# Embedding look-up: the one-hot rows of each feature are built by the Vector and Scalar engines together

A Trainium2 kernel in raw Bass, reviewed for correctness before it was run.

## The reference

~~~python
import numpy as np
import jax
import jax.numpy as jnp
def _softmax(x, axis=-1):
    return jax.nn.softmax(x, axis=axis)
def _gelu(x):
    return jax.nn.gelu(x, approximate=True)
def _silu(x):
    return jax.nn.silu(x)
def _sigmoid(x):
    return jax.nn.sigmoid(x)
def _layernorm(x, axis=-1, eps=1e-05):
    m = jnp.mean(x, axis=axis, keepdims=True)
    v = jnp.var(x, axis=axis, keepdims=True)
    return (x - m) / jnp.sqrt(v + eps)
def _scatter_add(tgt, idx, src, axis=0):
    return tgt.at[idx].add(src)
def _segment_sum(src, seg, n):
    return jax.ops.segment_sum(src, seg, n)
kernel_name = 'mk_dlrm_tower_d1_rec_r8_ae8f63'
def setup_inputs(seed: int=0):
    np.random.seed(seed)
    _w = jnp.asarray
    def _rec_inputs():
        import jax
        import jax.numpy as jnp
        _tk = jax.random.key(seed)
        dense_ctx = jax.random.normal(jax.random.fold_in(_tk, 190), (512, 16), jnp.float32)
        ids = jnp.stack([jax.random.randint(jax.random.fold_in(_tk, 200 + f), (512,), 0, v, jnp.int32) for f, v in enumerate([1000, 125000, 12500, 1000, 12500, 1250, 1000, 12500, 1250, 1000, 1250, 1250, 12500, 12500, 1000, 12500, 1250, 1000, 1250, 12500, 1000, 1000, 12500, 1000, 1000, 1000, 1000])], axis=1)
        tbl_0 = 0.05 * jax.random.normal(jax.random.fold_in(_tk, 500 + 0), (1000, 128), jnp.float32)
        tbl_1 = 0.05 * jax.random.normal(jax.random.fold_in(_tk, 500 + 1), (125000, 128), jnp.float32)
        tbl_2 = 0.05 * jax.random.normal(jax.random.fold_in(_tk, 500 + 2), (12500, 128), jnp.float32)
        tbl_3 = 0.05 * jax.random.normal(jax.random.fold_in(_tk, 500 + 3), (1000, 128), jnp.float32)
        tbl_4 = 0.05 * jax.random.normal(jax.random.fold_in(_tk, 500 + 4), (12500, 128), jnp.float32)
        tbl_5 = 0.05 * jax.random.normal(jax.random.fold_in(_tk, 500 + 5), (1250, 128), jnp.float32)
        tbl_6 = 0.05 * jax.random.normal(jax.random.fold_in(_tk, 500 + 6), (1000, 128), jnp.float32)
        tbl_7 = 0.05 * jax.random.normal(jax.random.fold_in(_tk, 500 + 7), (12500, 128), jnp.float32)
        tbl_8 = 0.05 * jax.random.normal(jax.random.fold_in(_tk, 500 + 8), (1250, 128), jnp.float32)
        tbl_9 = 0.05 * jax.random.normal(jax.random.fold_in(_tk, 500 + 9), (1000, 128), jnp.float32)
        tbl_10 = 0.05 * jax.random.normal(jax.random.fold_in(_tk, 500 + 10), (1250, 128), jnp.float32)
        tbl_11 = 0.05 * jax.random.normal(jax.random.fold_in(_tk, 500 + 11), (1250, 128), jnp.float32)
        tbl_12 = 0.05 * jax.random.normal(jax.random.fold_in(_tk, 500 + 12), (12500, 128), jnp.float32)
        tbl_13 = 0.05 * jax.random.normal(jax.random.fold_in(_tk, 500 + 13), (12500, 128), jnp.float32)
        tbl_14 = 0.05 * jax.random.normal(jax.random.fold_in(_tk, 500 + 14), (1000, 128), jnp.float32)
        tbl_15 = 0.05 * jax.random.normal(jax.random.fold_in(_tk, 500 + 15), (12500, 128), jnp.float32)
        tbl_16 = 0.05 * jax.random.normal(jax.random.fold_in(_tk, 500 + 16), (1250, 128), jnp.float32)
        tbl_17 = 0.05 * jax.random.normal(jax.random.fold_in(_tk, 500 + 17), (1000, 128), jnp.float32)
        tbl_18 = 0.05 * jax.random.normal(jax.random.fold_in(_tk, 500 + 18), (1250, 128), jnp.float32)
        tbl_19 = 0.05 * jax.random.normal(jax.random.fold_in(_tk, 500 + 19), (12500, 128), jnp.float32)
        tbl_20 = 0.05 * jax.random.normal(jax.random.fold_in(_tk, 500 + 20), (1000, 128), jnp.float32)
        tbl_21 = 0.05 * jax.random.normal(jax.random.fold_in(_tk, 500 + 21), (1000, 128), jnp.float32)
        tbl_22 = 0.05 * jax.random.normal(jax.random.fold_in(_tk, 500 + 22), (12500, 128), jnp.float32)
        tbl_23 = 0.05 * jax.random.normal(jax.random.fold_in(_tk, 500 + 23), (1000, 128), jnp.float32)
        tbl_24 = 0.05 * jax.random.normal(jax.random.fold_in(_tk, 500 + 24), (1000, 128), jnp.float32)
        tbl_25 = 0.05 * jax.random.normal(jax.random.fold_in(_tk, 500 + 25), (1000, 128), jnp.float32)
        tbl_26 = 0.05 * jax.random.normal(jax.random.fold_in(_tk, 500 + 26), (1000, 128), jnp.float32)
        _rk = jax.random.fold_in(_tk, 7)
        W_top1 = 0.0521996 * jax.random.normal(jax.random.fold_in(_tk, 801), (367, 512), jnp.float32)
        W_top2 = 0.0441942 * jax.random.normal(jax.random.fold_in(_tk, 802), (512, 256), jnp.float32)
        W_top3 = 0.0625 * jax.random.normal(jax.random.fold_in(_tk, 803), (256, 1), jnp.float32)
        b_top1 = jnp.zeros((512,), jnp.float32)
        b_top2 = jnp.zeros((256,), jnp.float32)
        return (dense_ctx, ids, tbl_0, tbl_1, tbl_2, tbl_3, tbl_4, tbl_5, tbl_6, tbl_7, tbl_8, tbl_9, tbl_10, tbl_11, tbl_12, tbl_13, tbl_14, tbl_15, tbl_16, tbl_17, tbl_18, tbl_19, tbl_20, tbl_21, tbl_22, tbl_23, tbl_24, tbl_25, tbl_26, W_top1, b_top1, W_top2, b_top2, W_top3)
    dense_ctx, ids, tbl_0, tbl_1, tbl_2, tbl_3, tbl_4, tbl_5, tbl_6, tbl_7, tbl_8, tbl_9, tbl_10, tbl_11, tbl_12, tbl_13, tbl_14, tbl_15, tbl_16, tbl_17, tbl_18, tbl_19, tbl_20, tbl_21, tbl_22, tbl_23, tbl_24, tbl_25, tbl_26, W_top1, b_top1, W_top2, b_top2, W_top3 = _rec_inputs()
    def _L0_rec_setup():
        import jax, jax.numpy as jnp
        import numpy as np
        B, F, D = (2048, 27, 128)
        _TRIL_I, _TRIL_J = np.tril_indices(F, k=-1)
        key = jax.random.key(seed)
        features = jax.random.normal(key, (B, F, D), dtype=jnp.float32)
        return {'features': features}
    _L0_rec_all = _L0_rec_setup()
    _L0_rec_in = {k: v for k, v in _L0_rec_all.items() if k in ()}
    del _L0_rec_all
    return {'dense_ctx': dense_ctx, 'ids': ids, 'tbl_0': tbl_0, 'tbl_1': tbl_1, 'tbl_2': tbl_2, 'tbl_3': tbl_3, 'tbl_4': tbl_4, 'tbl_5': tbl_5, 'tbl_6': tbl_6, 'tbl_7': tbl_7, 'tbl_8': tbl_8, 'tbl_9': tbl_9, 'tbl_10': tbl_10, 'tbl_11': tbl_11, 'tbl_12': tbl_12, 'tbl_13': tbl_13, 'tbl_14': tbl_14, 'tbl_15': tbl_15, 'tbl_16': tbl_16, 'tbl_17': tbl_17, 'tbl_18': tbl_18, 'tbl_19': tbl_19, 'tbl_20': tbl_20, 'tbl_21': tbl_21, 'tbl_22': tbl_22, 'tbl_23': tbl_23, 'tbl_24': tbl_24, 'tbl_25': tbl_25, 'tbl_26': tbl_26, 'W_top1': W_top1, 'b_top1': b_top1, 'W_top2': W_top2, 'b_top2': b_top2, 'W_top3': W_top3}
def reference(dense_ctx, ids, tbl_0, tbl_1, tbl_2, tbl_3, tbl_4, tbl_5, tbl_6, tbl_7, tbl_8, tbl_9, tbl_10, tbl_11, tbl_12, tbl_13, tbl_14, tbl_15, tbl_16, tbl_17, tbl_18, tbl_19, tbl_20, tbl_21, tbl_22, tbl_23, tbl_24, tbl_25, tbl_26, W_top1, b_top1, W_top2, b_top2, W_top3):
    import jax
    import jax.numpy as jnp
    def _L0_rec_ref(features):
        import jax, jax.numpy as jnp
        import numpy as np
        B, F, D = (2048, 27, 128)
        _TRIL_I, _TRIL_J = np.tril_indices(F, k=-1)
        xactions = jnp.einsum('bfd,bgd->bfg', features, features)
        activations = xactions[:, _TRIL_I, _TRIL_J]
        return activations
    e = jnp.stack([tbl_0[ids[:, 0]], tbl_1[ids[:, 1]], tbl_2[ids[:, 2]], tbl_3[ids[:, 3]], tbl_4[ids[:, 4]], tbl_5[ids[:, 5]], tbl_6[ids[:, 6]], tbl_7[ids[:, 7]], tbl_8[ids[:, 8]], tbl_9[ids[:, 9]], tbl_10[ids[:, 10]], tbl_11[ids[:, 11]], tbl_12[ids[:, 12]], tbl_13[ids[:, 13]], tbl_14[ids[:, 14]], tbl_15[ids[:, 15]], tbl_16[ids[:, 16]], tbl_17[ids[:, 17]], tbl_18[ids[:, 18]], tbl_19[ids[:, 19]], tbl_20[ids[:, 20]], tbl_21[ids[:, 21]], tbl_22[ids[:, 22]], tbl_23[ids[:, 23]], tbl_24[ids[:, 24]], tbl_25[ids[:, 25]], tbl_26[ids[:, 26]]], axis=1)
    z = _L0_rec_ref(e)
    z = z.reshape(z.shape[0], -1)
    h = jnp.concatenate([z, dense_ctx], axis=1)
    h = jnp.maximum(h @ W_top1 + b_top1, 0.0)
    h = jnp.maximum(h @ W_top2 + b_top2, 0.0)
    y = h @ W_top3
    return y
_drawn_inputs = setup_inputs
def setup_inputs(seed=0):
    import zlib
    import numpy as np
    out = dict(_drawn_inputs(seed))
    spreads = {'b_top1': (0.0, 0.1), 'b_top2': (0.0, 0.1)}
    factors = {}
    for name, (base, spread) in spreads.items():
        noise = np.random.default_rng([zlib.crc32(name.encode()), seed]).standard_normal(out[name].shape)
        drawn = base * np.exp(spread * noise) if base else spread * noise
        out[name] = jnp.asarray(drawn.astype(out[name].dtype))
    for name, factor in factors.items():
        out[name] = (out[name] * factor).astype(out[name].dtype)
    return out
~~~

## The kernel before

This version passed the check below.

~~~python
from contextlib import ExitStack
import concourse.bass as bass
from concourse import mybir
F32 = mybir.dt.float32
F32R = mybir.dt.float32r
F16 = mybir.dt.float16
I32 = mybir.dt.int32
U32 = mybir.dt.uint32
ALU = mybir.AluOpType
ACT = mybir.ActivationFunctionType
P = 128
DMA = 16
FEATURES = 27
D = 128
LOOKED = [0, 3, 6, 9, 14, 17, 20, 21, 23, 24, 25]
GATHERED = [[1, 2, 4, 5], [7, 8, 10, 11], [12, 13, 15, 16], [18, 19, 22, 26]]
FEATURE_AT = [*LOOKED, *(f for group in GATHERED for f in group)]
CHUNKS = 8
VOCAB = P * CHUNKS
N_LOOK = len(LOOKED)
N_GATHER = FEATURES - N_LOOK
GROUPS = len(GATHERED)
TILES = 4
TURNS = TILES * GROUPS
RING = 2
HIGHS = 3
FIRST_ONEHOTS = 3
ONEHOTS = 12
SIDE = FEATURES - 1
SLOTS = 32
WEIGHTS = SLOTS + SIDE
QUARTERS = 4
STEPS = 8
G_RING = 3
PARTS = [(0, 2), (2, 3), (3, 4)]
WIDEST = 2 * P
def pair_of(i):
    return i * (i - 1) // 2
def turned_by_dve(n):
    return n >= 3 * GROUPS and n % 2 == 0
def turned_before(n, dve):
    return sum(turned_by_dve(x) == dve for x in range(n))
def build(nc, dense_ctx, ids_rows, ids_look, tbl_look, tables, W_top1, b_top1, W_top2, b_top2, W_top3, y):
    batch, n_dense = dense_ctx.shape
    n_in, n_h1 = W_top1.shape
    n_h2 = W_top2.shape[1]
    pairs = pair_of(FEATURES)
    k1 = [(k, min(P, n_in - k)) for k in range(0, n_in, P)]
    m1, m2 = n_h1 // P, n_h2 // P
    half1 = m1 // 2
    parts = [(a * P, b * P) for a, b in PARTS]
    assert n_in == pairs + n_dense and m2 == 2 and m1 == 4 and batch == TILES * P
    with ExitStack() as ctx:
        def sb(name, shape, dt=F32):
            return ctx.enter_context(nc.sbuf_tensor(name, shape, dt))
        def ps(name, shape):
            return ctx.enter_context(nc.psum_tensor(name, shape, F32))
        def sem(name):
            return ctx.enter_context(nc.semaphore(name))
        ident = sb("ident", [P, P])
        ident16 = sb("ident16", [P, P], F16)
        vocab_col = sb("vocab_col", [P, CHUNKS], I32)
        vocab = sb("vocab", [P, CHUNKS])
        ids_all = sb("ids_all", [P, TILES, FEATURES], I32)
        ids_l = sb("ids_l", [N_LOOK, batch], I32)
        ids16 = sb("ids16", [N_LOOK, batch], F16)
        early = sb("early", [P, N_LOOK * CHUNKS * D])
        ids_row = sb("ids_row", [P, RING, batch], F16)
        high = sb("high", [P, HIGHS, CHUNKS, D], F32R)
        low = sb("low", [P, RING, CHUNKS, D], F32R)
        onehot = sb("onehot", [P, ONEHOTS, batch], F32R)
        X = sb("X", [P, 2, N_GATHER, D])
        ET = sb("ET", [P, batch, SLOTS])
        Z = sb("Z", [P, TILES, len(k1) * P])
        ZT = sb("ZT", [P, len(k1), batch])
        h1T = sb("h1T", [P, m1, WIDEST])
        h2T = sb("h2T", [P, m2, WIDEST])
        w1 = sb("w1", [P, len(k1), n_h1])
        w2 = sb("w2", [P, m1, n_h2])
        w3 = sb("w3", [P, m2])
        b1 = sb("b1", [P, m1])
        b2 = sb("b2", [P, m2])
        y_sb = sb("y_sb", [1, batch])
        ps_l = [ps(f"ps_l{i}", [P, 512]) for i in range(2)]
        ps_i = [ps(f"ps_i{i}", [P, 512]) for i in range(2)]
        ps_x = [ps(f"ps_x{i}", [P, 4, P]) for i in range(2)]
        ps_g = [ps(f"ps_g{i}", [P, 512]) for i in range(2)]
        tbl = early[:, 0:N_LOOK * CHUNKS * D].rearrange("v (f c d) -> v f c d", f=N_LOOK, c=CHUNKS)
        G = early[0:SIDE, 0:G_RING * SIDE * P].rearrange("j (t i p) -> j t i p", t=G_RING, i=SIDE)
        ident_zero, ident_ready, ident16_ready = sem("ident_zero"), sem("ident_ready"), sem("ident16_ready")
        numbered, vocab_ready = sem("numbered"), sem("vocab_ready")
        ids_in, look_in, ids16_ready = sem("ids_in"), sem("look_in"), sem("ids16_ready")
        ids_spread, row_ready = sem("ids_spread"), sem("row_ready")
        high_ready, low_ready = sem("high_ready"), sem("low_ready")
        tbl_in = [sem(f"tbl_in{f}") for f in range(N_LOOK)]
        onehot_ready = sem("onehot_ready")
        chunk_done, et_l = sem("chunk_done"), sem("et_l")
        edge_ready = sem("edge_ready")
        x_in = [[sem(f"x_in{b}{g}") for g in range(GROUPS)] for b in range(2)]
        turned = sem("turned")
        et_x_dve, et_x_act = sem("et_x_dve"), sem("et_x_act")
        dense_in, w1_in, w2_in, small_in = sem("dense_in"), sem("w1_in"), sem("w2_in"), sem("small_in")
        dots, g_dve, g_act = sem("dots"), sem("g_dve"), sem("g_act")
        z_laid, z_kept, z_turned, zt_kept = sem("z_laid"), sem("z_kept"), sem("z_turned"), sem("zt_kept")
        h1_done, h1_dve, h1_act = sem("h1_done"), sem("h1_dve"), sem("h1_act")
        h2_done, h2_dve, h2_act = sem("h2_done"), sem("h2_dve"), sem("h2_act")
        y_done, y_kept, y_out = sem("y_done"), sem("y_kept"), sem("y_out")
        block = ctx.enter_context(nc.Block())
        @block.sync
        def _(sp):
            sp.dma_start(ids_l[:, :], ids_look).then_inc(look_in, DMA)
            sp.dma_start(ids_all[:, :, :], ids_rows.rearrange("(t p) f -> p t f", t=TILES)).then_inc(ids_in, DMA)
            for f in range(1, N_LOOK):
                sp.dma_start(tbl[:, f, :, :].rearrange("v c d -> v (c d)"), tbl_look[f, :, :]).then_inc(tbl_in[f], DMA)
            sp.dma_start(Z[:, :, pairs:n_in], dense_ctx.rearrange("(t p) c -> p t c", t=TILES)).then_inc(dense_in, DMA)
            for c, (k, kn) in enumerate(k1):
                sp.dma_start(w1[0:kn, c, :], W_top1[k:k + kn, :]).then_inc(w1_in, DMA)
            sp.dma_start(w2[:, :, :], W_top2.rearrange("(c p) n -> p c n", p=P)).then_inc(w2_in, DMA)
            sp.wait_ge(y_kept, len(PARTS))
            sp.dma_start(y.rearrange("b o -> o b"), y_sb[:, :]).then_inc(y_out, DMA)
            sp.wait_ge(y_out, DMA)
        @block.gpsimd
        def _(pool):
            pool.memset(ident[:, :], 0.0).then_inc(ident_zero, 1)
            pool.iota(vocab_col[:, :], pattern=[[1, CHUNKS]], base=0, channel_multiplier=CHUNKS).then_inc(numbered, 1)
            pool.wait_ge(ident_zero, 1)
            pool.affine_select(out=ident[:, :], in_=ident[:, :], compare_op=ALU.not_equal, fill=1.0,
                               base=0, pattern=[[-1, P]], channel_multiplier=1).then_inc(ident_ready, 1)
            pool.wait_ge(ids_in, DMA)
            for t in range(TILES):
                at = 0
                for g, group in enumerate(GATHERED):
                    if t >= 2:
                        pool.wait_ge(turned, (t - 2) * GROUPS + g + 1)
                    for f in group:
                        pool.indirect_dma_start(
                            out=X[:, t % 2, at, :], out_offset=None, in_=tables[f][:, :],
                            in_offset=bass.IndirectOffsetOnAxis(ap=ids_all[:, t, f:f + 1].bitcast(U32), axis=0),
                        ).then_inc(x_in[t % 2][g], DMA)
                        at += 1
        @block.tensor
        def _(pe):
            def spread_ids(f):
                if f >= 2:
                    pe.wait_ge(row_ready, f - 1)
                pe.matmul(ps_i[f % 2][:, 0:batch], ident16[0:N_LOOK, f:f + 1].to_broadcast([N_LOOK, P]),
                          ids16[:, :], start=True, stop=True).then_inc(ids_spread, 1)
            def look_up(f):
                pe.wait_ge(high_ready, f + 1)
                pe.wait_ge(low_ready, f + 1)
                if f >= 2:
                    pe.wait_ge(et_l, f - 1)
                for c in range(CHUNKS):
                    at = f * CHUNKS + c
                    pe.wait_ge(onehot_ready, at + 1)
                    pe.matmul(ps_l[f % 2][:, 0:batch], high[:, f % HIGHS, c, :], onehot[:, at % ONEHOTS, :],
                              start=(c == 0), stop=False)
                    pe.matmul(ps_l[f % 2][:, 0:batch], low[:, f % RING, c, :], onehot[:, at % ONEHOTS, :],
                              start=False, stop=(c == CHUNKS - 1)).then_inc(chunk_done, 1)
            def turn(n):
                t, g = divmod(n, GROUPS)
                size = len(GATHERED[g])
                at = sum(len(x) for x in GATHERED[:g])
                pe.wait_ge(x_in[t % 2][g], (t // 2 + 1) * DMA * size)
                if n >= 2:
                    if turned_by_dve(n - 2):
                        pe.wait_ge(et_x_dve, turned_before(n - 1, True))
                    else:
                        pe.wait_ge(et_x_act, turned_before(n - 1, False))
                for x in range(size):
                    last = pe.transpose(ps_x[n % 2][:, x, :], X[:, t % 2, at + x, :], ident[:, :])
                last.then_inc(turned, 1)
            def products(t, r):
                e = t * QUARTERS + r
                if r == 0:
                    if t == 0:
                        pe.wait_ge(et_l, N_LOOK)
                        pe.wait_ge(edge_ready, 2)
                    if turned_before((t + 1) * GROUPS, True):
                        pe.wait_ge(et_x_dve, turned_before((t + 1) * GROUPS, True))
                    pe.wait_ge(et_x_act, turned_before((t + 1) * GROUPS, False))
                if e >= 2:
                    pe.wait_ge(g_dve, 2 * (e - 1))
                    pe.wait_ge(g_act, 2 * (e - 1))
                for n in range(STEPS):
                    for h in range(2):
                        first = t * P + 64 * h + 2 * (r * STEPS + n)
                        two = ET[:, first:first + 2, :]
                        last = pe.matmul(ps_g[e % 2][64 * h:64 * h + WEIGHTS, n * 2 * SIDE:(n + 1) * 2 * SIDE],
                                         two.rearrange("d s f -> d (s f)")[:, 0:WEIGHTS], two[:, :, 1:FEATURES],
                                         start=True, stop=True)
                last.then_inc(dots, 1)
            def lay(t):
                pe.wait_ge(g_dve, 2 * QUARTERS * (t + 1))
                pe.wait_ge(g_act, 2 * QUARTERS * (t + 1))
                if t:
                    pe.wait_ge(z_kept, t)
                for i in range(1, FEATURES):
                    last = pe.transpose(ps_i[0][:, pair_of(i):pair_of(i + 1)], G[0:i, t % G_RING, i - 1, :],
                                        ident[0:i, 0:i])
                last.then_inc(z_laid, 1)
            def turn_z(t):
                pe.wait_ge(z_kept, t + 1)
                if t == 0:
                    pe.wait_ge(dense_in, DMA)
                else:
                    pe.wait_ge(zt_kept, t)
                for c, (k, kn) in enumerate(k1):
                    last = pe.transpose(ps_i[1][:, c * P:(c + 1) * P], Z[:, t, k:k + P], ident[:, :])
                last.then_inc(z_turned, 1)
            def first_layer(n):
                start, end = parts[n]
                w = end - start
                pe.wait_ge(zt_kept, end // P)
                if n == 0:
                    pe.wait_ge(w1_in, len(k1) * DMA)
                else:
                    pe.wait_ge(h2_act, n)
                for m in range(m1):
                    if n and m == half1:
                        pe.wait_ge(y_kept, n)
                    for c, (k, kn) in enumerate(k1):
                        last = pe.matmul(ps_l[m // half1][:, (m % half1) * w:(m % half1 + 1) * w],
                                         w1[0:kn, c, m * P:(m + 1) * P], ZT[0:kn, c, start:end],
                                         start=(c == 0), stop=(c == len(k1) - 1))
                    if m % half1 == half1 - 1:
                        last.then_inc(h1_done, 1)
            def second_layer(n):
                start, end = parts[n]
                w = end - start
                if n == 0:
                    pe.wait_ge(w2_in, DMA)
                pe.wait_ge(h1_act, (n + 1) * half1)
                for m in range(m2):
                    for c in range(m1):
                        if m == 0 and c == half1:
                            pe.wait_ge(h1_dve, (n + 1) * half1)
                        last = pe.matmul(ps_l[m][:, 0:w], w2[:, c, m * P:(m + 1) * P], h1T[:, c, 0:w],
                                         start=(c == 0), stop=(c == m1 - 1))
                    last.then_inc(h2_done, 1)
            def third_layer(n):
                start, end = parts[n]
                w = end - start
                if n == 0:
                    pe.wait_ge(small_in, 3 * DMA)
                pe.wait_ge(h2_act, n + 1)
                pe.wait_ge(h2_dve, n + 1)
                for c in range(m2):
                    last = pe.matmul(ps_l[1][0:1, WIDEST:WIDEST + w], w3[:, c:c + 1], h2T[:, c, 0:w],
                                     start=(c == 0), stop=(c == m2 - 1))
                last.then_inc(y_done, 1)
            pe.wait_ge(ident16_ready, 1)
            pe.wait_ge(ids16_ready, 1)
            spread_ids(0)
            spread_ids(1)
            pe.wait_ge(ident_ready, 1)
            look_up(0)
            spread_ids(2)
            turn(0)
            look_up(1)
            spread_ids(3)
            look_up(2)
            spread_ids(4)
            turn(1)
            look_up(3)
            spread_ids(5)
            turn(2)
            look_up(4)
            spread_ids(6)
            turn(3)
            look_up(5)
            spread_ids(7)
            look_up(6)
            spread_ids(8)
            turn(4)
            look_up(7)
            spread_ids(9)
            turn(5)
            look_up(8)
            spread_ids(10)
            turn(6)
            look_up(9)
            look_up(10)
            turn(7)
            products(0, 0)
            products(0, 1)
            products(0, 2)
            products(0, 3)
            turn(8)
            products(1, 0)
            lay(0)
            products(1, 1)
            turn_z(0)
            products(1, 2)
            turn(9)
            products(1, 3)
            turn(10)
            lay(1)
            turn_z(1)
            first_layer(0)
            turn(11)
            second_layer(0)
            turn(12)
            products(2, 0)
            products(2, 1)
            third_layer(0)
            products(2, 2)
            turn(13)
            products(2, 3)
            lay(2)
            turn(14)
            turn_z(2)
            first_layer(1)
            turn(15)
            products(3, 0)
            products(3, 1)
            second_layer(1)
            products(3, 2)
            products(3, 3)
            third_layer(1)
            lay(3)
            turn_z(3)
            first_layer(2)
            second_layer(2)
            third_layer(2)
        def et_part(n):
            t, g = divmod(n, GROUPS)
            size = len(GATHERED[g])
            at = N_LOOK + sum(len(x) for x in GATHERED[:g])
            return ET[:, t * P:(t + 1) * P, at:at + size], ps_x[n % 2][:, 0:size, :].rearrange("d f p -> d p f")
        def g_part(t, r, q):
            first = 32 * q + r * STEPS
            bank = ps_g[(t * QUARTERS + r) % 2][32 * q:32 * q + SIDE, 0:STEPS * 2 * SIDE]
            bank = bank.rearrange("j (p s i) -> j s i p", s=2, i=SIDE)
            return G[:, t % G_RING, :, first:first + STEPS], bank[:, q % 2, :, :]
        @block.vector
        def _(dve):
            def subtract(f):
                dve.wait_ge(high_ready, f + 1)
                if f >= RING:
                    dve.wait_ge(chunk_done, (f - RING + 1) * CHUNKS)
                dve.tensor_tensor(low[:, f % RING, :, :].rearrange("v c d -> v (c d)"),
                                  tbl[:, f, :, :].rearrange("v c d -> v (c d)"),
                                  high[:, f % HIGHS, :, :].rearrange("v c d -> v (c d)").bitcast(F32),
                                  ALU.subtract).then_inc(low_ready, 1)
            def make_onehot(f, first, end):
                dve.wait_ge(row_ready, f + 1)
                for c in range(first, end):
                    at = f * CHUNKS + c
                    if at >= ONEHOTS:
                        dve.wait_ge(chunk_done, at - ONEHOTS + 1)
                    dve.tensor_scalar(onehot[:, at % ONEHOTS, :], ids_row[:, f % RING, :], vocab[:, c:c + 1], None,
                                      ALU.is_equal).then_inc(onehot_ready, 1)
            def keep_turned(n):
                dve.wait_ge(turned, n + 1)
                dve.tensor_copy(*et_part(n)).then_inc(et_x_dve, 1)
            def keep_products(t, r):
                dve.wait_ge(dots, t * QUARTERS + r + 1)
                if r == 0 and t >= G_RING:
                    dve.wait_ge(z_laid, t - G_RING + 1)
                for q in range(2):
                    dve.tensor_copy(*g_part(t, r, q)).then_inc(g_dve, 1)
            def keep_z(t):
                dve.wait_ge(z_laid, t + 1)
                dve.tensor_copy(Z[:, t, 0:pairs], ps_i[0][:, 0:pairs]).then_inc(z_kept, 1)
            def keep_h1(n):
                w = parts[n][1] - parts[n][0]
                dve.wait_ge(h1_done, n * 2 + 2)
                if n:
                    dve.wait_ge(h2_done, m2 * n)
                for m in range(half1, m1):
                    dve.tensor_scalar(h1T[:, m, 0:w], ps_l[1][:, (m - half1) * w:(m - half1 + 1) * w],
                                      b1[:, m:m + 1], 0.0, ALU.add, ALU.max).then_inc(h1_dve, 1)
            def keep_h2(n):
                w = parts[n][1] - parts[n][0]
                dve.wait_ge(h2_done, n * m2 + 2)
                if n:
                    dve.wait_ge(y_done, n)
                dve.tensor_scalar(h2T[:, 1, 0:w], ps_l[1][:, 0:w], b2[:, 1:2], 0.0, ALU.add, ALU.max).then_inc(h2_dve, 1)
            def keep_y(n):
                start, end = parts[n]
                dve.wait_ge(y_done, n + 1)
                dve.tensor_copy(y_sb[:, start:end], ps_l[1][0:1, WIDEST:WIDEST + end - start]).then_inc(y_kept, 1)
            dve.memset(Z[:, :, n_in:len(k1) * P], 0.0).then_inc(edge_ready, 1)
            dve.memset(ET[:, 0:batch:2, FEATURES:SLOTS], 0.0).then_inc(edge_ready, 1)
            dve.wait_ge(ident_ready, 1)
            dve.tensor_copy(ident16[:, :], ident[:, :]).then_inc(ident16_ready, 1)
            dve.wait_ge(look_in, DMA)
            dve.tensor_copy(ids16[:, :], ids_l[:, :]).then_inc(ids16_ready, 1)
            dve.wait_ge(vocab_ready, 1)
            make_onehot(0, 0, FIRST_ONEHOTS)
            subtract(0)
            make_onehot(0, FIRST_ONEHOTS, CHUNKS)
            for f in range(1, N_LOOK):
                subtract(f)
                make_onehot(f, 0, CHUNKS)
            dve.wait_ge(small_in, 3 * DMA)
            keep_products(0, 0)
            keep_products(0, 1)
            keep_products(0, 2)
            keep_products(0, 3)
            keep_products(1, 0)
            keep_z(0)
            keep_products(1, 1)
            keep_products(1, 2)
            keep_products(1, 3)
            keep_z(1)
            keep_h1(0)
            keep_h2(0)
            keep_turned(12)
            keep_products(2, 0)
            keep_products(2, 1)
            keep_y(0)
            keep_products(2, 2)
            keep_products(2, 3)
            keep_z(2)
            keep_turned(14)
            keep_h1(1)
            keep_products(3, 0)
            keep_products(3, 1)
            keep_h2(1)
            keep_products(3, 2)
            keep_products(3, 3)
            keep_y(1)
            keep_z(3)
            keep_h1(2)
            keep_h2(2)
            keep_y(2)
        @block.scalar
        def _(act):
            def keep_row(f):
                act.wait_ge(ids_spread, f + 1)
                if f >= RING:
                    act.wait_ge(onehot_ready, (f - RING + 1) * CHUNKS)
                act.copy(ids_row[:, f % RING, :], ps_i[f % 2][:, 0:batch]).then_inc(row_ready, 1)
            def keep_high(f):
                act.wait_ge(tbl_in[f], DMA)
                if f >= HIGHS:
                    act.wait_ge(chunk_done, (f - HIGHS + 1) * CHUNKS)
                act.copy(high[:, f % HIGHS, :, :].rearrange("v c d -> v (c d)"),
                         tbl[:, f, :, :].rearrange("v c d -> v (c d)")).then_inc(high_ready, 1)
            def keep_looked_up(f):
                act.wait_ge(chunk_done, (f + 1) * CHUNKS)
                act.copy(ET[:, :, f], ps_l[f % 2][:, 0:batch]).then_inc(et_l, 1)
            def keep_turned(n):
                act.wait_ge(turned, n + 1)
                act.copy(*et_part(n)).then_inc(et_x_act, 1)
            def keep_products(t, r):
                act.wait_ge(dots, t * QUARTERS + r + 1)
                if r == 0 and t >= G_RING:
                    act.wait_ge(z_laid, t - G_RING + 1)
                for q in range(2, 4):
                    act.copy(*g_part(t, r, q)).then_inc(g_act, 1)
            def keep_zt(t):
                act.wait_ge(z_turned, t + 1)
                act.copy(ZT[:, :, t * P:(t + 1) * P],
                         ps_i[1][:, 0:len(k1) * P].rearrange("z (c p) -> z c p", c=len(k1))).then_inc(zt_kept, 1)
            def keep_h1(n):
                w = parts[n][1] - parts[n][0]
                act.wait_ge(h1_done, n * 2 + 1)
                if n:
                    act.wait_ge(h2_done, m2 * n)
                for m in range(half1):
                    act.activation(h1T[:, m, 0:w], ps_l[0][:, m * w:(m + 1) * w], ACT.Relu, bias=b1[:, m:m + 1]) \
                       .then_inc(h1_act, 1)
            def keep_h2(n):
                w = parts[n][1] - parts[n][0]
                act.wait_ge(h2_done, n * m2 + 1)
                if n:
                    act.wait_ge(y_done, n)
                act.activation(h2T[:, 0, 0:w], ps_l[0][:, 0:w], ACT.Relu, bias=b2[:, 0:1]).then_inc(h2_act, 1)
            act.dma_start(tbl[:, 0, :, :].rearrange("v c d -> v (c d)"), tbl_look[0, :, :]).then_inc(tbl_in[0], DMA)
            act.wait_ge(numbered, 1)
            act.copy(vocab[:, :], vocab_col[:, :]).then_inc(vocab_ready, 1)
            with nc.allow_non_contiguous_dma(reason="biases and W_top3, one value per partition"):
                act.dma_start(b1[:, :], b_top1.rearrange("(m p) -> p m", p=P)).then_inc(small_in, DMA)
                act.dma_start(b2[:, :], b_top2.rearrange("(m p) -> p m", p=P)).then_inc(small_in, DMA)
                act.dma_start(w3[:, :], W_top3.rearrange("(m p) o -> p (m o)", p=P)).then_inc(small_in, DMA)
            keep_row(0)
            keep_high(0)
            keep_row(1)
            keep_high(1)
            keep_high(2)
            keep_row(2)
            keep_looked_up(0)
            keep_turned(0)
            keep_high(3)
            keep_row(3)
            keep_looked_up(1)
            keep_high(4)
            keep_row(4)
            keep_looked_up(2)
            keep_turned(1)
            keep_high(5)
            keep_row(5)
            keep_looked_up(3)
            keep_turned(2)
            keep_high(6)
            keep_row(6)
            keep_looked_up(4)
            keep_turned(3)
            keep_high(7)
            keep_row(7)
            keep_looked_up(5)
            keep_high(8)
            keep_row(8)
            keep_looked_up(6)
            keep_turned(4)
            keep_high(9)
            keep_row(9)
            keep_looked_up(7)
            keep_turned(5)
            keep_high(10)
            keep_row(10)
            keep_looked_up(8)
            keep_turned(6)
            keep_looked_up(9)
            keep_looked_up(10)
            keep_turned(7)
            act.wait_ge(small_in, 3 * DMA)
            keep_products(0, 0)
            keep_products(0, 1)
            keep_products(0, 2)
            keep_products(0, 3)
            keep_turned(8)
            keep_products(1, 0)
            keep_products(1, 1)
            keep_zt(0)
            keep_products(1, 2)
            keep_turned(9)
            keep_products(1, 3)
            keep_turned(10)
            keep_zt(1)
            keep_h1(0)
            keep_turned(11)
            keep_h2(0)
            keep_products(2, 0)
            keep_products(2, 1)
            keep_products(2, 2)
            keep_turned(13)
            keep_products(2, 3)
            keep_zt(2)
            keep_h1(1)
            keep_turned(15)
            keep_products(3, 0)
            keep_products(3, 1)
            keep_h2(1)
            keep_products(3, 2)
            keep_products(3, 3)
            keep_zt(3)
            keep_h1(2)
            keep_h2(2)
def kernel(**inputs):
    import numpy as np
    import concourse.bacc as bacc
    from concourse import mybir
    from concourse.bass_utils import run_bass_kernel_spmd
    nc = bacc.Bacc("TRN2", target_bir_lowering=False, num_devices=1)
    arrays, aps = {}, {}
    def give(name, value):
        value = np.ascontiguousarray(value)
        arrays[f"in_{name}"] = value
        aps[name] = nc.dram_tensor(f"in_{name}", value.shape, mybir.dt.from_np(value.dtype),
                                   kind="ExternalInput").ap()
        return aps[name]
    ids = np.asarray(inputs["ids"])
    batch = ids.shape[0]
    order = [32 * (2 * (p // 64) + p % 2) + p % 64 // 2 for p in range(P)]
    placed = ids.reshape(TILES, P, FEATURES)[:, order].reshape(batch, FEATURES)
    row_of = []
    for i in range(FEATURES):
        for j in range(i):
            a, b = FEATURE_AT[i], FEATURE_AT[j]
            row_of.append(pair_of(max(a, b)) + min(a, b))
    W1 = np.asarray(inputs["W_top1"])
    row_of.extend(range(len(row_of), W1.shape[0]))
    looked = np.zeros((N_LOOK, VOCAB, D), np.float32)
    for n, f in enumerate(LOOKED):
        table = np.asarray(inputs[f"tbl_{f}"])
        assert table.shape[0] <= VOCAB
        looked[n, :table.shape[0]] = table
    tables = {f: give(f"tbl_{f}", inputs[f"tbl_{f}"]) for group in GATHERED for f in group}
    y = nc.dram_tensor("out_y", (batch, 1), mybir.dt.float32, kind="ExternalOutput").ap()
    build(nc, give("dense_ctx", inputs["dense_ctx"]), give("ids", placed),
          give("ids_look", placed[:, LOOKED].T), give("tbl_look", looked.reshape(N_LOOK, P, CHUNKS * D)), tables,
          give("W_top1", W1[row_of]), give("b_top1", inputs["b_top1"]), give("W_top2", inputs["W_top2"]),
          give("b_top2", inputs["b_top2"]), give("W_top3", inputs["W_top3"]), y)
    result = run_bass_kernel_spmd(nc, [arrays], core_ids=[0])
    return result.results[0]["out_y"]
~~~

## The change

Each looked-up feature needs eight one-hot chunks of the ids against the vocabulary, and the Vector engine built all of them. This version leaves seven to it and gives the last to the Scalar engine, which forms `|vocab - id|` in a small fp16 buffer and then `relu(1 - distance)`. That gives 1 on a match and 0 elsewhere, with every value exact. Separate semaphores count each engine's chunks, and the tensor engine waits on the one that belongs to the chunk it is about to use.

~~~diff
--- before.py
+++ after.py
@@ -24,8 +24,9 @@
 TURNS = TILES * GROUPS
 RING = 2
 HIGHS = 3
 FIRST_ONEHOTS = 3
+COMPARED = CHUNKS - 1
 ONEHOTS = 12
 SIDE = FEATURES - 1
 SLOTS = 32
 WEIGHTS = SLOTS + SIDE
@@ -68,8 +69,9 @@
         ids_row = sb("ids_row", [P, RING, batch], F16)
         high = sb("high", [P, HIGHS, CHUNKS, D], F32R)
         low = sb("low", [P, RING, CHUNKS, D], F32R)
         onehot = sb("onehot", [P, ONEHOTS, batch], F32R)
+        distance = sb("distance", [P, batch], F16)
         X = sb("X", [P, 2, N_GATHER, D])
         ET = sb("ET", [P, batch, SLOTS])
         Z = sb("Z", [P, TILES, len(k1) * P])
         ZT = sb("ZT", [P, len(k1), batch])
@@ -92,9 +94,9 @@
         ids_in, look_in, ids16_ready = sem("ids_in"), sem("look_in"), sem("ids16_ready")
         ids_spread, row_ready = sem("ids_spread"), sem("row_ready")
         high_ready, low_ready = sem("high_ready"), sem("low_ready")
         tbl_in = [sem(f"tbl_in{f}") for f in range(N_LOOK)]
-        onehot_ready = sem("onehot_ready")
+        onehot_ready, distance_ready, onehot_act = sem("onehot_ready"), sem("distance_ready"), sem("onehot_act")
         chunk_done, et_l = sem("chunk_done"), sem("et_l")
         edge_ready = sem("edge_ready")
         x_in = [[sem(f"x_in{b}{g}") for g in range(GROUPS)] for b in range(2)]
         turned = sem("turned")
@@ -151,9 +153,12 @@
                 if f >= 2:
                     pe.wait_ge(et_l, f - 1)
                 for c in range(CHUNKS):
                     at = f * CHUNKS + c
-                    pe.wait_ge(onehot_ready, at + 1)
+                    if c < COMPARED:
+                        pe.wait_ge(onehot_ready, f * COMPARED + c + 1)
+                    else:
+                        pe.wait_ge(onehot_act, f + 1)
                     pe.matmul(ps_l[f % 2][:, 0:batch], high[:, f % HIGHS, c, :], onehot[:, at % ONEHOTS, :],
                               start=(c == 0), stop=False)
                     pe.matmul(ps_l[f % 2][:, 0:batch], low[:, f % RING, c, :], onehot[:, at % ONEHOTS, :],
                               start=False, stop=(c == CHUNKS - 1)).then_inc(chunk_done, 1)
@@ -389,12 +394,12 @@
             dve.tensor_copy(ids16[:, :], ids_l[:, :]).then_inc(ids16_ready, 1)
             dve.wait_ge(vocab_ready, 1)
             make_onehot(0, 0, FIRST_ONEHOTS)
             subtract(0)
-            make_onehot(0, FIRST_ONEHOTS, CHUNKS)
+            make_onehot(0, FIRST_ONEHOTS, COMPARED)
             for f in range(1, N_LOOK):
                 subtract(f)
-                make_onehot(f, 0, CHUNKS)
+                make_onehot(f, 0, COMPARED)
             dve.wait_ge(small_in, 3 * DMA)
             keep_products(0, 0)
             keep_products(0, 1)
             keep_products(0, 2)
@@ -430,16 +435,30 @@
         def _(act):
             def keep_row(f):
                 act.wait_ge(ids_spread, f + 1)
                 if f >= RING:
-                    act.wait_ge(onehot_ready, (f - RING + 1) * CHUNKS)
+                    act.wait_ge(onehot_ready, (f - RING + 1) * COMPARED)
                 act.copy(ids_row[:, f % RING, :], ps_i[f % 2][:, 0:batch]).then_inc(row_ready, 1)
             def keep_high(f):
                 act.wait_ge(tbl_in[f], DMA)
                 if f >= HIGHS:
                     act.wait_ge(chunk_done, (f - HIGHS + 1) * CHUNKS)
                 act.copy(high[:, f % HIGHS, :, :].rearrange("v c d -> v (c d)"),
                          tbl[:, f, :, :].rearrange("v c d -> v (c d)")).then_inc(high_ready, 1)
+            def last_onehot(f):
+                at = f * CHUNKS + COMPARED
+                act.wait_ge(row_ready, f + 1)
+                if f:
+                    act.wait_ge(onehot_act, f)
+                else:
+                    act.wait_ge(vocab_ready, 1)
+                act.activation(distance[:, :], ids_row[:, f % RING, :], ACT.Abs, bias=vocab[:, COMPARED:CHUNKS],
+                               scale=-1.0).then_inc(distance_ready, 1)
+                act.wait_ge(distance_ready, f + 1)
+                if at >= ONEHOTS:
+                    act.wait_ge(chunk_done, at - ONEHOTS + 1)
+                act.activation(onehot[:, at % ONEHOTS, :], distance[:, :], ACT.Relu, bias=1.0, scale=-1.0) \
+                   .then_inc(onehot_act, 1)
             def keep_looked_up(f):
                 act.wait_ge(chunk_done, (f + 1) * CHUNKS)
                 act.copy(ET[:, :, f], ps_l[f % 2][:, 0:batch]).then_inc(et_l, 1)
             def keep_turned(n):
@@ -479,42 +498,53 @@
             keep_row(0)
             keep_high(0)
             keep_row(1)
             keep_high(1)
+            last_onehot(0)
             keep_high(2)
             keep_row(2)
+            last_onehot(1)
             keep_looked_up(0)
             keep_turned(0)
             keep_high(3)
             keep_row(3)
+            last_onehot(2)
             keep_looked_up(1)
             keep_high(4)
             keep_row(4)
+            last_onehot(3)
             keep_looked_up(2)
             keep_turned(1)
             keep_high(5)
             keep_row(5)
+            last_onehot(4)
             keep_looked_up(3)
             keep_turned(2)
             keep_high(6)
             keep_row(6)
+            last_onehot(5)
             keep_looked_up(4)
             keep_turned(3)
             keep_high(7)
             keep_row(7)
+            last_onehot(6)
             keep_looked_up(5)
             keep_high(8)
             keep_row(8)
+            last_onehot(7)
             keep_looked_up(6)
             keep_turned(4)
             keep_high(9)
             keep_row(9)
+            last_onehot(8)
             keep_looked_up(7)
             keep_turned(5)
             keep_high(10)
             keep_row(10)
+            last_onehot(9)
             keep_looked_up(8)
             keep_turned(6)
+            last_onehot(10)
             keep_looked_up(9)
             keep_looked_up(10)
             keep_turned(7)
             act.wait_ge(small_in, 3 * DMA)
~~~

## The check

The check is the build for the chip, then a run in the instruction-level simulator with its race detector on. The run must end, and the outputs must be finite and agree with the reference within bounds. The ways it can end:

A. it passes
B. a data race: two accesses to the same memory (SBUF, PSUM or DRAM) that nothing orders, a PSUM bank conflict among them
C. a semaphore race: a wait that different increments can meet, or an increment or clear that is not ordered with a wait and can change what the wait sees
D. deadlock or hang: instructions wait on each other for ever, whether the build finds the cycle, the simulator stops, or the run times out
E. NaN or inf turns up in an output or on the way
F. wrong values: finite, but they differ from the reference by more than the check allows
G. a read of memory that was never written or still holds another tile's data, or an access out of bounds
H. the build refuses the kernel: no space, an operand or instruction that the hardware rules do not allow, or a check of the builder such as low-precision accumulation
I. the chip stops the program with an error

## The review, before the run

**`onehot` ring, 12 slots.** This now has two writers.
- The DVE writes chunks 0 to 6 and ACT writes chunk 7, at `at = f * CHUNKS + COMPARED`. Both keep the rule `wait_ge(chunk_done, at - ONEHOTS + 1)`.
- ACT's at=7 takes slot 7. The next user is at=19 (f=2, c=3, DVE), which waits for `chunk_done` 8. PE reaches 8 only after `pe.wait_ge(onehot_act, 1)`, so ACT write, PE read and DVE write are in order.
- In the other direction, ACT's at=15 takes slot 3, which the DVE filled as at=3. It waits for `chunk_done` 4, and that covers both the DVE write and the PE read.

**Counts.**
- `onehot_ready` now rises 7 per feature, 77 in all. PE waits for `f * COMPARED + c + 1`, at most 77.
- `keep_row(f)` waits for `(f - RING + 1) * COMPARED`, which is all seven DVE reads of feature f-2.
- `onehot_act` and `distance_ready` reach 11, and the last waits are for 11.
- Each of these semaphores has one incrementing engine, so no wait can be met by a mixture of increments.

**`ids_row`, two slots.** ACT is a new reader.
- The write after read needs `last_onehot(f-2)` ahead of `keep_row(f)`. The listed order has `keep_row(f+1)` and then `last_onehot(f)` for f=0 to 9, so this holds.
- Program order is backed by `act.wait_ge(distance_ready, f + 1)`, so the read has completed.
- The read after write is covered by `act.wait_ge(row_ready, f + 1)`.

**`distance`, one buffer.**
- The `Relu` reads it after `distance_ready` f+1.
- The next `Abs` overwrites it after `onehot_act` >= f, when the earlier `Relu` has completed.
- f=0 has no predecessor and instead waits for `vocab_ready`, which it needs for the bias column.

**Deadlock.** This is the serious suspicion, because ACT now feeds PE and also waits on PE.
- `last_onehot(0)` has at=7 and no chunk wait. It stands before `keep_row(2)`, whose `spread_ids(2)` follows `look_up(0)` on PE, so `look_up(0)` can finish.
- For f=1 to 9, `last_onehot(f)` needs `chunk_done` 8(f-1)+4. `keep_row(f+1)` has already waited for a spread issued after `look_up(f-1)`.
- ACT's earlier waits never need `look_up(f)`. For example, `keep_high(4)` needs 16, and `keep_looked_up(1)` needs 16 before `last_onehot(3)`.
- `last_onehot(10)` needs 76, the fourth chunk of `look_up(9)`. That look-up needs `et_l` 8, from `keep_looked_up(7)`, which comes earlier on ACT. Its PE predecessor `turn(6)` needs five ACT turns, and `keep_turned(4)` is also earlier.
- `look_up(10)` needs `et_l` 9, from `keep_looked_up(8)`, and `onehot_act` 11, both placed before `keep_looked_up(9)`.
- The DVE for f=9 needs at most `chunk_done` 67, which lies in `look_up(8)`. No cycle is found.

**Numerics.**
- Ids are at most 999 and `vocab` is 8p+7, at most 1023. The difference is an integer below 1024 and exact in fp16.
- `relu(1 - d)` is then exactly 0 or 1, also in fp32r. The two scales of -1 give `|vocab - id|` and `1 - d`.
- Nothing is read unwritten: both activations cover all 128 partitions and 512 columns.

**Build.**
- SBUF per partition sums to about 210,200 bytes with `distance` (1,024 new), below about 212,990 usable. This is tight but inside.
- About 60 semaphores are declared, out of the 256 on the core, of which some are reserved.
- The Trainium skill's page "ScalarE: Activation LUTs" lists relu and abs as filler in every table set, and says scale and bias may be immediates or `[128,1]` pointers.
- ACT already writes F32R through `act.copy` into `high`, so the output dtype of `onehot` is likely accepted.

**Unchanged and safe.** The `high` and `low` rings, the PSUM banks and the reuse of `early` as `G` still hang on `chunk_done`, `et_l` and `dots`. The new activations touch only SBUF, so no bank pairing changes.

**Least trust.** The second activation's literal `bias=1.0` deserves the least trust. The earlier version passed no literal bias to `activation`. After it comes the hand-interleaved ACT order.

Chances: A 89%, B 3%, C 1%, D 2%, E 0.5%, F 1%, G 0.5%, H 2.5%, I 0.5%.

Forecast: A

## The result

The version passed the check. It also gave the right result on a Trainium2 chip.

## An earlier try

An earlier version of this change failed with a data race:

~~~text
RaceCondition: Single-core race (core 0)
READ(ids_row) without proper synchronization with prior op WRITE(ids_row) which is Activation instruction #6, but this READ is only synchronized with Activation instructions through #0.
Prior Instruction I-1500 : ACT TensorCopy wait:S[ids_spread]>=1 out=[dt.float16@ids_row_set:[[1024, 128], [1, 512]]] in=[dt.float32@ps_i0_set:[[512, 128], [1, 512]]]  update:S[row_ready]++1
Current Instruction I-1507 : ACT Activation out=[dt.float16@distance_set:[[512, 128], [1, 512]]] in=[dt.float16@ids_row_set:[[1024, 128], [1, 512]], dt.float32@vocab_set+7:[[8, 128], [1, 1]], -1, 0] func=ActivationFunctionType.Abs  update:S[distance_ready]++1
~~~

From that version to this one:

~~~diff
--- before.py
+++ after.py
@@ -446,6 +446,11 @@
                          tbl[:, f, :, :].rearrange("v c d -> v (c d)")).then_inc(high_ready, 1)
             def last_onehot(f):
                 at = f * CHUNKS + COMPARED
+                act.wait_ge(row_ready, f + 1)
+                if f:
+                    act.wait_ge(onehot_act, f)
+                else:
+                    act.wait_ge(vocab_ready, 1)
                 act.activation(distance[:, :], ids_row[:, f % RING, :], ACT.Abs, bias=vocab[:, COMPARED:CHUNKS],
                                scale=-1.0).then_inc(distance_ready, 1)
                 act.wait_ge(distance_ready, f + 1)
~~~

## Why

The earlier try and this version differ only in the waits at the head of `last_onehot`, so those waits decide the race that was found.

**`ids_row`, write then read on one engine.** The tool reported `READ(ids_row) without proper synchronization with prior op WRITE(ids_row)`. Both instructions are on ACT.
- The prior copy waits on `S[ids_spread]>=1`, and `keep_row(f)` waits for f + 1, so it is `keep_row(0)`.
- Slot 0 is next written by `keep_row(2)`, which comes after `last_onehot(0)`, so the reader is the `Abs` of `last_onehot(0)`.
- Program order did not count as completion of the copy. Now `act.wait_ge(row_ready, f + 1)` holds the `Abs` until the copy has landed.
- For f=0, the reported pair, the waits in `keep_row(f+1)` do not do this job. There `keep_row(1)` waits only for a spread that itself needs no `row_ready`.

**`distance`, read then overwritten.** `act.wait_ge(distance_ready, f + 1)` orders each `Abs` before its `Relu`. `act.wait_ge(onehot_act, f)` orders that `Relu` before the next `Abs`.
- For f=1 to 9 a second chain exists: `keep_row(f+1)` waits for a spread issued after `look_up(f-1)`, which waited for `onehot_act` f.
- For f=10 that chain is missing. The ACT waits after `last_onehot(9)` reach only `look_up(8)` and `turn(6)`, which do not need the tenth increment. There the explicit wait carries the order.
- A version without only this wait was not run.

**`vocab`.** ACT writes it, and `last_onehot(0)` reads column 7 as its bias. `act.wait_ge(vocab_ready, 1)` orders the two. Later features follow on the same engine. The earlier error names only `ids_row`, so the evidence does not show whether `vocab` would have been reported.

**`ids_row`, read then overwritten.** The `onehot_ready` wait in `keep_row(f)` counts only DVE's reads of the old row. ACT's own read is covered because `last_onehot(f-2)` precedes it and waits for `distance_ready`. Had `keep_row(f+2)` stood before `last_onehot(f)`, ACT would wait for `spread_ids(f+2)`, which PE issues after `look_up(f)`, and that look-up needs the chunk ACT had yet to make: a deadlock. This slip was not run.

**Counts.** `onehot_ready` now ends at 77. Two old waits would have asked for more than DVE can make (neither was run):
- `pe.wait_ge(onehot_ready, at + 1)` would ask for 88.
- The old factor `CHUNKS` in `keep_row(9)` would ask for 64, while DVE can make only 63 before row 9 exists.

**`onehot` ring.** Both writers use the global index `at` and wait for `at - ONEHOTS + 1` on `chunk_done`. ACT's at=15 reuses slot 3 after `chunk_done` 4. DVE's at=19 reuses ACT's slot 7 after `chunk_done` 8, which PE reaches only after `onehot_act` 1.

**ACT and PE waiting on each other.** `look_up(f)` needs `onehot_act` f+1, and `keep_looked_up(f)` needs all of `look_up(f)`. Every `last_onehot(f)` stands before `keep_looked_up(f)` on ACT. Swapping that pair would be a cycle: ACT would wait for the chunk it had yet to make (not run). `last_onehot(10)` needs `chunk_done` 76, the fourth chunk of `look_up(9)`. What that look-up needs from ACT comes earlier on ACT.

**Numbers.** Ids are at most 999 and the vocabulary entry is 8p+7, at most 1023. The distance is an integer up to 1023, exact in fp16. `relu(1 - d)` is then 1 at d=0 and 0 at every other distance.

The evidence does not settle whether the `onehot_act` and `vocab_ready` waits are needed for a pass, since all three were added together. It also shows nothing about speed.

## On a chip

A simulator pass leaves open whether the engine's real pipelining and activation tables agree with the model, but here one Trainium2 run also gave the right result. The Trainium skill's VectorE page reports stale same-engine reads on trn2 between two consecutive instructions with no semaphore, and says that one intervening Vector instruction removes them. Other ACT instructions stand between each pair that the added waits order, so whether those waits matter on the chip is open; no chip run of the earlier try is shown.

## The review in hindsight

The forecast was right. The deciding step was treating ACT's own write and read of `ids_row` as a hazard and closing it with a line: "The read after write is covered by `act.wait_ge(row_ready, f + 1)`." The earlier try fails at that access when the added waits are absent. The review also paired `distance` with `onehot_act`, and the bias column at f=0 with `vocab_ready`, so it accounted for each added wait.

Two weaknesses are real but changed nothing. The place of least trust was given to `bias=1.0`, an acceptance question, while the same-engine hand-over was the part that had failed before. The claim "ACT's earlier waits never need `look_up(f)`" was backed by examples and `turn(6)`. The other `keep_turned` waits on ACT were not traced in writing, although they hold: `turn(0)` to `turn(5)` follow `look_up(0)`, `look_up(2)`, `look_up(3)`, `look_up(4)`, `look_up(6)` and `look_up(7)`. Each of these comes before the look-up whose last chunk ACT makes next.

## What to carry to other kernels

When work moves to an engine that already produces its input, add a semaphore wait between that engine's own write and its new read: the race detector here did not accept program order on ACT. Check every buffer the new instructions touch in both directions, including single scratch buffers and operands such as a bias column. When one ready semaphore is split between two engines, recount every wait on it with the new totals, and place each new step ahead of any wait on its own engine that depends on it.
